# A change to a kernel

A Trainium2 kernel in Tile for eight cores. Each change is traced through the code before it is run; then its result is given, and at the end why.

## The inputs

From the reference program:

~~~python
kernel_name = 'mk_seq_preln_d1_jaxref_r4_206d28'
~~~

The reference program's inputs, by name, type and shape, before any split over the cores:

~~~text
L0_attn_x: bfloat16 [8, 1024, 256]
L0_attn_Wqkv: bfloat16 [256, 768]
L0_attn_Wo: bfloat16 [256, 256]
L0_attn_bo: bfloat16 [256]
L0_ffn_cn_w1: bfloat16 [256, 256]
L0_ffn_cn_b1: bfloat16 [256]
L0_ffn_cn_w2: bfloat16 [256, 128]
L0_ffn_cn_b2: bfloat16 [128]
L0_ffn_cn_w3: bfloat16 [128, 64]
L0_ffn_cn_b3: bfloat16 [64]
L0_ffn_cn_w4: bfloat16 [64, 1]
L0_ffn_cn_b4: bfloat16 [1]
L0_ffn_gc_w1: bfloat16 [256, 128]
L0_ffn_gc_b1: bfloat16 [128]
L0_ffn_gc_w2: bfloat16 [128, 64]
L0_ffn_gc_b2: bfloat16 [64]
L0_ffn_gc_w3: bfloat16 [64, 1]
L0_ffn_gc_b3: bfloat16 [1]
L0_ffn_adaptive_range: bfloat16 [1]
~~~

## The kernel

This version passes the check below. Parts that the changes do not touch are left out, as marked.

~~~python
from contextlib import ExitStack
import ml_dtypes
import numpy as np
from concourse import bass, mybir
from concourse.libnrt import get_dma_mask_from_physical, logical_to_physical_core_id, PhysicalAddress
BF = mybir.dt.bfloat16
F32 = mybir.dt.float32
ACT = mybir.ActivationFunctionType
ALU = mybir.AluOpType
T, C, H, D = 1024, 256, 16, 16
G = 4
EPS = 1e-5
def input_shard_spec():
    return {"L0_attn_x": (("core_a", "core_b", "hbm"), None, None)}
def _constants():
    half = D // 2
    inv = 1.0 / 10000.0 ** (np.arange(half, dtype=np.float64) / half)
    ang = np.arange(T, dtype=np.float64)[None, :] * inv[:, None]
    cos = np.repeat(np.cos(ang), 2, axis=0)
    sin = np.repeat(np.sin(ang), 2, axis=0)
    sin[0::2] *= -1.0
    trig = np.tile(np.concatenate([cos, sin], axis=0), (4, 1))
    bf = ml_dtypes.bfloat16
    return trig.astype(bf), np.eye(128).astype(bf)
def kernel(tc, ins, outs):
# ... lines 26 to 30 left out
    I = {k.replace("L0_", ""): v for k, v in ins.items()}
# ... lines 32 to 36 left out
    ):
# ... lines 38 to 40 left out
        x = cp.tile([128, 8, C], BF, name="x")
        nc.sync.dma_start(out=x[:, 0:4, :], in_=xv[:, 0:4, :])
        wqkv = cp.tile([128, 2, 768], BF, name="wqkv")
        nc.scalar.dma_start(out=wqkv[:], in_=I["attn_Wqkv"][:, :].rearrange("(k p) n -> p k n", p=128))
        eye = cp.tile([128, 128], BF, name="eye")
        nc.sync.dma_start(out=eye[:], in_=eye_d[:, :])
        trig = cp.tile([128, T], BF, name="trig")
        nc.scalar.dma_start(out=trig[:], in_=trig_d[:, :])
        nc.sync.dma_start(out=x[:, 4:8, :], in_=xv[:, 4:8, :])
        def load(key, shape, view):
            t = cp.tile(shape, BF, name="w_" + key)
            nc.sync.dma_start(out=t[:], in_=view)
            return t
# ... lines 54 to 57 left out
        w4 = cp.tile([128, 2], BF, name="w4")
        nc.gpsimd.memset(w4[:], 0.0)
        b3 = cp.tile([128, 1], BF, name="b3")
# ... lines 61 to 76 left out
        wq = cp.tile([128, 2, H, 32], BF, name="wq")
        wk = cp.tile([128, 2, H, 32], BF, name="wk")
        V = cp.tile([128, 8, H, 32], BF, name="V")
        xn = cp.tile([128, 8, C], BF, name="xn")
        xnT = cp.tile([128, 2, T], BF, name="xnT")
        Qa = cp.tile([128, G, T], BF, name="Qa")
        Ka = cp.tile([128, G, T], BF, name="Ka")
        Kr = cp.tile([128, G, T], BF, name="Kr")
        On = cp.tile([128, 8, C], BF, name="On")
        recs = cp.tile([128, 8, H], F32, name="recs")
        OT = cp.tile([128, 2, T], BF, name="OT")
        xb = cp.tile([128, 8, C], F32, name="xb")
        x1 = cp.tile([128, 8, C], F32, name="x1")
        x0 = cp.tile([128, 8, C], BF, name="x0")
        x0T = cp.tile([128, 2, T], BF, name="x0T")
        j0 = cp.tile([128, 8, C], BF, name="j0")
        n0 = cp.tile([128, 8, C], BF, name="n0")
        AB = cp.tile([128, 8, 2 * C], BF, name="AB")
        warm = cp.tile([128, 512], BF, name="warm")
        one = cp.tile([128, 1], BF, name="one")
        nc.gpsimd.memset(one[:], 1.0)
        ones = cp.tile([128, 1], BF, name="ones")
        nc.gpsimd.memset(ones[:], 1.0 / T)
        eps = cp.tile([128, 1], F32, name="eps")
        nc.gpsimd.memset(eps[:], EPS)
        tri = cp.tile([128, 2, 128], BF, name="tri")
        nc.gpsimd.memset(tri[:], 1.0)
        nc.gpsimd.affine_select(
            tri[:], tri[:], pattern=[[0, 2], [1, 128]], compare_op=ALU.is_ge, fill=0.0, base=0, channel_multiplier=-1
        )
        vcopy = nc.vector.tensor_copy
        def ln_stats(src, t0, n):
            mv = wp.tile([128, n, 2], F32, name="bnmv", bufs=3)
            for i in range(n):
                st = wp.tile([128, 6], F32, name="bnst", bufs=3)
                nc.vector.bn_stats(st[:], src[:, t0 + i, :])
                nc.vector.bn_aggr(mv[:, i, :], st[:])
            return mv
        def ln_apply(src, dst, t0, n, mv):
            r = wp.tile([128, n], F32, name="rstd", bufs=3)
            nc.scalar.activation(r[:], mv[:, :, 1], ACT.Ln, bias=eps[:])
            nc.scalar.activation(r[:], r[:], ACT.Exp, scale=-0.5)
            for i in range(n):
                nc.vector.tensor_scalar(
                    dst[:, t0 + i, :], src[:, t0 + i, :], mv[:, i, 0:1], r[:, i : i + 1], ALU.subtract, ALU.mult
                )
        misc_from = [(pp, "misc", 1)]
        I32 = mybir.dt.int32
        def ln_newton(src, dst, t0, n, mv, between={}):
            u = wp.tile([128, n], F32, name="nv", bufs=3)
            nc.vector.tensor_scalar(u[:], mv[:, :, 1], EPS, 0.5, ALU.add, ALU.mult)
            y = wp.tile([128, n], F32, name="ny", bufs=3)
            nc.vector.tensor_scalar(y[:].bitcast(I32), u[:].bitcast(I32), 1, None, ALU.logical_shift_right)
            nc.vector.tensor_scalar(y[:].bitcast(I32), y[:].bitcast(I32), -1, 0x5F3759DF - (1 << 22), ALU.mult, ALU.add)
            t = wp.tile([128, n], F32, name="nt", bufs=3)
            for it in range(2):
                nc.vector.tensor_tensor(t[:], y[:], y[:], ALU.mult)
                if it + 1 in between:
                    between[it + 1]()
                nc.vector.tensor_tensor(t[:], t[:], u[:], ALU.mult)
                nc.vector.scalar_tensor_tensor(y[:], t[:], 1.5, y[:], ALU.subtract, ALU.mult)
            for i in range(n):
                nc.vector.tensor_scalar(
                    dst[:, t0 + i, :], src[:, t0 + i, :], mv[:, i, 0:1], y[:, i : i + 1], ALU.subtract, ALU.mult
                )
        def misc(shape, dt, name):
            pool, tag, bufs = misc_from[0]
            return pool.tile(shape, dt, name=name, tag=tag, bufs=bufs)
        def transposes(src, dstT, t0, n, eng):
            ps = misc([128, 2, n, 128], BF, "tp")
            for i in range(n):
                for k in range(2):
                    nc.tensor.transpose(ps[:, k, i, :], src[:, t0 + i, k * 128 : (k + 1) * 128], eye[:])
            eng(dstT[:, :, t0 * 128 : (t0 + n) * 128], ps[:].rearrange("p k a b -> p k (a b)"))
        def project(w, dst, g, qt, ps):
            sl = slice(qt * 512, (qt + 1) * 512)
            for k in range(2):
                nc.tensor.matmul(
                    ps, w[:, k, 4 * g : 4 * g + 4, :].rearrange("p h d -> p (h d)"), xnT[:, k, sl],
                    start=(k == 0), stop=(k == 1),
                )
            nc.vector.tensor_tensor(dst[:, g, sl], ps, trig[:, sl], ALU.mult)
        swap = [i ^ 16 for i in range(32)]
        def rotate_k(g, c0, w):
            ks = wp.tile([128, 512], BF, name="ks", bufs=2)
            nc.vector.stream_shuffle(ks[:, 0:w], Ka[:, g, c0 : c0 + w], mask=swap)
            nc.vector.tensor_tensor(Kr[:, g, c0 : c0 + w], Ka[:, g, c0 : c0 + w], ks[:, 0:w], ALU.add)
        def project_k(g, qt, ps):
            project(wk, Ka, g, qt, ps)
            rotate_k(g, qt * 512, 512)
        def values(t, n, ps, eng):
            for j in range(n):
                for k in range(2):
                    nc.tensor.matmul(
                        ps[:, j, :], xnT[:, k, (t + j) * 128 : (t + j + 1) * 128], wqkv[:, k, 512:768],
                        start=(k == 0), stop=(k == 1),
                    )
            eng(V[:, t : t + n, :, 0:16], ps.rearrange("p j (h d) -> p j h d", d=16))
        def f_q(g, qt):
            return lambda: project(wq, Qa, g, qt, misc([128, 512], F32, "qp")[:])
        def f_k(g, qt):
            return lambda: project_k(g, qt, misc([128, 512], F32, "kp")[:])
        def f_v(t):
            return lambda: values(t, 2, misc([128, 2, C], F32, "vp")[:], vcopy)
        def units(qt):
            d = 4 * qt
            u = [[(kb, 0, 512, 0)] for kb in range(d)]
            return u + [[(d, 0, 512, 0)], [(d + 1, 128, 384, 0), (d + 3, 384, 128, 384)], [(d + 2, 256, 256, 0)]]
        order = [(0, 0), (1, 0), (0, 1), (1, 1), (2, 0), (3, 0), (2, 1), (3, 1)]
        steps = [(g, qt, u, i) for g, qt in order for i, u in enumerate(units(qt))]
        Ps, Os, osbs = {}, {}, {}
        def scores(s, pair):
            g, qt, unit, _ = steps[s]
            S = sp.tile([128, 2, 512], F32, name="S", tag="S", bufs=3)
            P = wp.tile([128, 2, 512], BF, name="P", bufs=8)
            Ps[s, pair] = P
            for kb, c0, w, off in unit:
                for j in range(2):
                    r = 32 * (2 * pair + j)
                    nc.tensor.matmul(
                        S[:, j, off : off + w],
                        Kr[r : r + 32, g, kb * 128 : (kb + 1) * 128],
                        Qa[r : r + 32, g, qt * 512 + c0 : qt * 512 + 512],
                        start=True, stop=True, skip_group_check=True,
                    )
            width = sum(u[2] for u in unit)
            nc.scalar.activation(P[:, :, 0:width], S[:, :, 0:width], ACT.Exp, scale=D**-0.5)
            for kb, c0, w, off in unit:
                if kb >= 4 * qt and s >= len(steps) - 2:
                    blk = P[:, :, off : off + 128]
                    nc.vector.tensor_tensor(blk, blk, tri[:], ALU.mult)
# ... lines 208 to 213 left out
        def weighted(s):
            g, qt, unit, i = steps[s]
            if i == 0:
                Os[g, qt] = pp.tile([128, 512], F32, name="O", tag="O", bufs=1)
            O = Os[g, qt]
            n = len(units(qt))
            for kb, c0, w, off in unit:
                for pair in range(2):
                    P = Ps[s, pair]
                    for j in range(2):
                        h = 2 * pair + j
                        nc.tensor.matmul(
                            O[32 * h : 32 * h + 32, c0:512], V[:, kb, 4 * g + h, :], P[:, j, off : off + w],
                            start=(i == 0), stop=(i == n - 1), skip_group_check=True,
                            tile_position=(0, 32 * h),
                        )
            return i == n - 1
        def normalize(g, t, osb, n):
            ps = misc([128, n, 4, 32], BF, "ot")
            for i in range(n):
                nc.tensor.transpose(
                    ps[:, i, :, :].rearrange("p h d -> p (h d)"), osb[:, i * 128 : (i + 1) * 128], eye[:]
                )
            rec = recs[:, t : t + n, 4 * g : 4 * g + 4].unsqueeze(3)
            nc.vector.reciprocal(rec, ps[:, :, :, 16:17])
            nc.vector.tensor_tensor(
                On[:, t : t + n, 64 * g : 64 * g + 64].rearrange("p t (h d) -> p t h d", d=16),
                ps[:, :, :, 0:16], rec.to_broadcast([128, n, 4, 16]), ALU.mult,
            )
        def flip(k, t, n, eng):
            ps = misc([128, n, 128], BF, "flip")
            for i in range(n):
                nc.tensor.transpose(ps[:, i, :], On[:, t + i, k * 128 : (k + 1) * 128], eye[:])
            eng(OT[:, k, t * 128 : (t + n) * 128], ps[:].rearrange("p a b -> p (a b)"))
        def finish_group(g, qt):
            osbs[g, qt] = wp.tile([128, 512], BF, name="osb", bufs=2)
            vcopy(osbs[g, qt][:], Os[g, qt][:])
        def out_proj(t, ks, dst):
            ps = misc([128, 2, C], F32, "yp")
            for j in range(2):
                for k in ks:
                    nc.tensor.matmul(
                        ps[:, j, :], OT[:, k, (t + j) * 128 : (t + j + 1) * 128], wo[:, k, :],
                        start=(k == ks[0]), stop=(k == ks[-1]),
                    )
            nc.vector.tensor_tensor(dst[:, t : t + 2, :], ps[:], xb[:, t : t + 2, :], ALU.add)
        def twist(t):
            q = [x0[:, t : t + 2, 64 * m : 64 * m + 64] for m in range(4)]
            z = [j0[:, t : t + 2, 64 * m : 64 * m + 64] for m in range(4)]
            nc.gpsimd.tensor_copy(z[0], q[2])
            nc.gpsimd.tensor_scalar(z[1], q[3], -1.0, None, ALU.mult)
            nc.gpsimd.tensor_scalar(z[2], q[0], -1.0, None, ALU.mult)
            nc.gpsimd.tensor_copy(z[3], q[1])
            nc.vector.tensor_scalar(n0[:, t : t + 2, :], x0[:, t : t + 2, :], -1.0, None, ALU.mult)
        def f_ab(t, eng):
            def go():
                ps = misc([128, 2 * C], F32, "abp")
                for k in range(2):
                    nc.tensor.matmul(
                        ps[:], x0T[:, k, t * 128 : (t + 1) * 128], wAB[:, k, :], start=(k == 0), stop=(k == 1)
                    )
                eng(AB[:, t, :], ps[:])
            return go
        gparts = [cp.tile([128, 2], F32, name=f"gs{i}") for i in range(2)]
        th0 = cp.tile([128, 4], F32, name="th0")
        def gsum(t0):
            ps = misc([128, 2], F32, "gm")
            for t in range(t0, t0 + 4):
                for k in range(2):
                    nc.tensor.matmul(
                        ps[:, k : k + 1], x0[:, t, k * 128 : (k + 1) * 128], ones[:],
                        start=(t == t0 and k == 0), stop=(t == t0 + 3), skip_group_check=True,
                    )
            nc.vector.tensor_copy(gparts[t0 // 4][:], ps[:])
        mvs = {}
        def first_half():
            def stats(t):
                out_proj(t, [0, 1], x1)
                mvs[t] = ln_stats(x1, t, 2)
            def apply(t):
                ln_apply(x1, x0, t, 2, mvs[t])
                twist(t)
            return stats, apply
        for dst, off, copy in ((wk, 256, nc.gpsimd.tensor_copy), (wq, 0, nc.gpsimd.tensor_copy)):
            src = wqkv[:, :, off : off + 256]
            for k in range(2):
                copy(dst[:, k, :, 0:16], src[:, k, :].rearrange("p (h d) -> p h d", d=16))
                s5 = src[:, k, :].rearrange("p (h i two) -> p h i two", i=8, two=2)
                d5 = dst[:, k, :, 16:32].rearrange("p h (i two) -> p h i two", two=2)
                copy(d5[:, :, :, 0], s5[:, :, :, 1])
                copy(d5[:, :, :, 1], s5[:, :, :, 0])
        nc.gpsimd.memset(V[:, :, :, 16:32], 1.0)
        def s_half():
            return sp.tile([128, 2, 512], F32, name="kq0", tag="S", bufs=3)[:, 0, :]
        def rstd(mv, n):
            r = wp.tile([128, n], F32, name="rstd", bufs=3)
            nc.scalar.activation(r[:], mv[:, :, 1], ACT.Ln, bias=eps[:])
            nc.scalar.activation(r[:], r[:], ACT.Exp, scale=-0.5)
            return r
        def shift(mv, r, n):
            nb = wp.tile([128, n], F32, name="nmean", bufs=3)
            nc.vector.scalar_tensor_tensor(nb[:], mv[:, :, 0], -1.0, r[:], ALU.mult, ALU.mult)
            return nb
        def apply_act(t, nb, r, i):
            nc.scalar.activation(
                xn[:, t, :], x[:, t, :], ACT.Identity, bias=nb[:, i : i + 1], scale=r[:, i : i + 1]
            )
        def apply_dve(t, mv, r, i):
            nc.vector.tensor_scalar(
                xn[:, t, :], x[:, t, :], mv[:, i, 0:1], r[:, i : i + 1], ALU.subtract, ALU.mult
            )
        def stats_into(mv, i, t):
            st = wp.tile([128, 6], F32, name="bnst", bufs=3)
            nc.vector.bn_stats(st[:], x[:, t, :])
            nc.vector.bn_aggr(mv[:, i, :], st[:])
        def flip_xn(t, n, dsts):
            for i in range(n):
                for k in range(2):
                    nc.tensor.transpose(dsts[k][:, i * 128 : (i + 1) * 128], xn[:, t + i, k * 128 : (k + 1) * 128], eye[:])
        def s_bf(name):
            return sp.tile([128, 2, 512], BF, name=name, tag="S", bufs=3)
        def start():
# ... lines 336 to 339 left out
            mv = [wp.tile([128, 2, 2], F32, name=f"mv{i}", bufs=1) for i in range(4)]
# ... lines 341 to 374 left out
            project(wq, Qa, 1, 0, pp.tile([128, 512], F32, name="q10", tag="O", bufs=1)[:])
# ... lines 376 to 381 left out
            values(0, 2, pp.tile([128, 2, C], F32, name="v0", tag="O", bufs=1)[:], vcopy)
            scores(2, 1)
            r3 = rstd(mv[3], 2)
            values(2, 2, misc([128, 2, C], F32, "v2")[:], vcopy)
            scores(3, 0)
            scores(3, 1)
            for i in range(2):
                apply_dve(6 + i, mv[3], r3, i)
        sgn = cp.tile([128, 1], F32, name="sgn")
        nc.gpsimd.memset(sgn[0:64, :], 1.0)
        nc.gpsimd.memset(sgn[64:128, :], -1.0)
        wAB = cp.tile([128, 2, 2 * C], BF, name="wAB")
        for k in range(2):
            nc.gpsimd.tensor_copy(wAB[:, k, 0:C], w1[:, k, :])
        nc.gpsimd.tensor_scalar(wAB[:, 0, C:], w1[:, 1, :], sgn[:], -1.0, ALU.mult, ALU.mult)
        nc.gpsimd.tensor_scalar(wAB[:, 1, C:], w1[:, 0, :], sgn[:], None, ALU.mult)
        g3r = cp.tile([64, 128], BF, name="g3r")
        nc.gpsimd.tensor_copy(g3r[:], g3[:].to_broadcast([64, 128]))
        b4h = cp.tile([128, 1], F32, name="b4h")
        nc.gpsimd.tensor_scalar(b4h[:], b4[:], 0.5, None, ALU.mult)
        gb3h = cp.tile([128, 1], F32, name="gb3h")
        nc.gpsimd.tensor_scalar(gb3h[:], gb3[:], 0.5, None, ALU.mult)
        c3 = cp.tile([128, 1], F32, name="c3")
        nc.gpsimd.tensor_scalar(c3[:], ar[:], 0.3, None, ALU.mult)
        c7 = cp.tile([128, 1], F32, name="c7")
        nc.gpsimd.tensor_scalar(c7[:], ar[:], 0.7, None, ALU.mult)
        mine = cp.tile([128, 8, C], BF, name="mine")
        cA = cp.tile([128, 1], F32, name="cA")
        def global_net():
            gm = wp.tile([128, 2], BF, name="gmean")
            nc.vector.tensor_tensor(gm[:], gparts[0][:], gparts[1][:], ALU.add)
            yield "PE", 0.05, 0.0
            ps = misc([128, 1], F32, "gh1")
            for k in range(2):
                nc.tensor.matmul(ps[:], g1[:, k, :], gm[:, k : k + 1], start=(k == 0), stop=(k == 1))
            yield "ACT", 0.15, 0.0
            gh1 = wp.tile([128, 1], BF, name="gh1s")
            nc.scalar.activation(gh1[:], ps[:], ACT.Gelu, bias=gb1[:])
            yield "PE", 0.03, 0.0
            ps = misc([64, 1], F32, "gh2")
            nc.tensor.matmul(ps[:], g2[:], gh1[:], start=True, stop=True)
            yield "ACT", 0.15, 0.0
            gh2 = wp.tile([64, 1], BF, name="gh2s")
            nc.scalar.activation(gh2[:], ps[:], ACT.Gelu, bias=gb2[:])
            yield "PE", 0.03, 0.0
            ps = misc([128, 1], F32, "gh3")
            nc.tensor.matmul(ps[:], g3r[:], gh2[:], start=True, stop=True)
            yield "ACT", 0.15, 0.0
            thg = wp.tile([128, 1], F32, name="thg")
            nc.scalar.activation(thg[:], ps[:], ACT.Tanh, bias=gb3h[:], scale=0.5)
            yield "DVE", 0.15, 0.0
            nc.vector.tensor_scalar(cA[:], thg[:], c7[:], 0.1, ALU.mult, ALU.add)
        chunks = [(0, 4), (4, 2), (6, 2)]
        def net(c, cyc):
            t0, n = chunks[c]
            w, half = 128 * n, 64 * n
            h1 = wp.tile([128, 2, 512], BF, name="h1", bufs=4)
            p1 = (0.11 if cyc else 0.11) * n
            yield "PE", 2 * p1, 0.16 * n if cyc else 0.0
            h1p = []
            for m in range(2):
                ps = fp.tile([128, 512], F32, name="h1p", tag="f", bufs=6)
                h1p.append(ps)
                if cyc == 0:
                    for k in range(2):
                        nc.tensor.matmul(
                            ps[:, 0:w], w1[:, k, m * 128 : (m + 1) * 128], x0T[:, k, t0 * 128 : t0 * 128 + w],
                            start=(k == 0), stop=(k == 1),
                        )
                else:
                    for i in range(n):
                        for q, d in enumerate(state[c, "diag"][i]):
                            nc.tensor.matmul(
                                ps[:, i * 128 : (i + 1) * 128],
                                AB[:, t0 + i, q * C + m * 128 : q * C + (m + 1) * 128], d,
                                start=(q == 0), stop=(q == 1), skip_group_check=True,
                            )
            yield "ACT", 0.3 + 0.22 * n, p1
            for m in range(2):
                nc.scalar.activation(h1[:, m, 0:w], h1p[m][:, 0:w], ACT.Gelu, bias=b1[:, m : m + 1])
            yield "PE", 0.16 * n, 0.08 * n
            ps = fp.tile([128, 512], F32, name="h2p", tag="f", bufs=6)
            for k in range(2):
                nc.tensor.matmul(ps[:, 0:w], w2[:, k, :], h1[:, k, 0:w], start=(k == 0), stop=(k == 1))
            yield "ACT", 0.15 + 0.11 * n, 0.0
            h2 = wp.tile([128, 512], BF, name="h2", bufs=4)
            nc.scalar.activation(h2[:, 0:w], ps[:, 0:w], ACT.Gelu, bias=b2[:])
            yield "PE", 0.08 * n, 0.0
            ps = fp.tile([128, 260], F32, name="h3p", tag="f", bufs=6)
            for j in range(2):
                nc.tensor.matmul(
                    ps[64 * j : 64 * j + 64, 0:half], w3[:], h2[:, j * half : (j + 1) * half], start=True, stop=True,
                    skip_group_check=True, tile_position=(0, 64 * j),
                )
            yield "ACT", 0.15 + 0.055 * n, 0.0
            h3 = wp.tile([128, 256], BF, name="h3", bufs=4)
            nc.scalar.activation(h3[:, 0:half], ps[:, 0:half], ACT.Gelu, bias=b3[:])
            yield "PE", 0.05, 0.0
            for i in range(n // 2):
                nc.tensor.matmul(
                    ps[:, 256 + i : 256 + n : n // 2], h3[:, i * 128 : (i + 1) * 128], w4[:], start=True, stop=True,
                    skip_group_check=True,
                )
            yield "ACT", 0.15, 0.0
            th = th0 if (c, cyc) == (0, 0) else wp.tile([128, n], F32, name=f"th{n}", bufs=4)
            nc.scalar.activation(th[:], ps[:, 256 : 256 + n], ACT.Tanh, bias=b4h[:], scale=0.5)
            state[c, "th"] = th
        def update(c, cyc):
            t0, n = chunks[c]
            def small(name):
                return wp.tile([128, n], F32, name=f"{name}{n}", bufs=4)
            cn = small("cn")
            nc.vector.tensor_scalar(cn[:], state[c, "th"][:], c3[:], cA[:], ALU.mult, ALU.add)
            if cyc == 2:
                for i in range(n):
                    base, js = state[c, "pre"][i]
# ... lines 498 to 512 left out
            for i in range(n):
                dd = []
                for v in vs:
# ... lines 516 to 518 left out
                    d = wp.tile([128, 128], BF, name="diag", bufs=16)
# ... lines 520 to 523 left out
        def prefinal(c):
            t0, n = chunks[c]
            state[c, "pre"] = []
            for i in range(0, n, 2):
                yield "PE", 0.95, 0.0
                js = pp.tile([128, 2, C], F32, name="js", tag=("O", "misc")[i // 2 if c == 0 else c - 1], bufs=1)
                s2 = fp.tile([128, 2, C], F32, name="s2", tag="f", bufs=6)
# ... lines 531 to 540 left out
                base = wp.tile([128, 2, C], F32, name="base", bufs=4)
                nc.vector.tensor_tensor(base[:], s2[:], x1[:, t0 + i : t0 + i + 2, :], ALU.add)
                state[c, "pre"] += [(base[:, j, :], js[:, j, :]) for j in range(2)]
        bad = cp.tile([1, 1], mybir.dt.int32, name="bad")
        DEN_MIN, DEN_MAX = 1e-20, 1e25
        low = cp.tile([128, 8 * H], F32, name="low")
        good = cp.tile([128, 8 * H], BF, name="good")
        def check_ranges():
            r = recs[:].rearrange("p t h -> p (t h)")
            return (
                lambda: nc.vector.tensor_scalar(low[:], r, 1.0 / DEN_MIN, None, ALU.is_le),
                lambda: nc.vector.scalar_tensor_tensor(good[:], r, 1.0 / DEN_MAX, low[:], ALU.is_ge, ALU.mult),
            )
        def count_bad():
            ps = misc([1, 8 * H], F32, "goods")
            nc.tensor.matmul(ps[:], one[:], good[:], start=True, stop=True)
            total = wp.tile([1, 1], F32, name="total", bufs=1)
            nc.vector.reduce_sum(total[:], ps[:], axis=mybir.AxisListType.X)
            nc.vector.tensor_scalar(bad[:], total[:], -1.0, float(128 * 8 * H), ALU.mult, ALU.add)
        def exact_softmax():
# ... lines 561 to 569 left out
            zero = wp.tile([128, 128], BF, name="zero", bufs=1)
# ... lines 571 to 574 left out
            rows = wp.tile([128, 4], F32, name="rows", bufs=1)
# ... lines 576 to 579 left out
            with tc.For_i(0, 8, hint_engines=()) as t:
                top = wp.tile([128, 2, H], F32, name="top", bufs=2)
                with tc.For_i(0, G, hint_engines=()) as g:
                    for j in range(4):
                        qz = wp.tile([128, 128], BF, name="qz", bufs=4)
# ... lines 585 to 597 left out
                neg = wp.tile([128, 128], BF, name="neg", bufs=2)
# ... lines 599 to 604 left out
            O = [pp.tile([128, 512], F32, name="Ox", tag=tag, bufs=1) for tag in ("O", "misc")]
            with tc.For_i(0, G, hint_engines=()) as g:
# ... lines 607 to 610 left out
                with tc.For_i(0, 8, hint_engines=()) as kb:
                    vb = wp.tile([128, 4, 32], BF, name="vb", bufs=2)
                    vcopy(vb[:], V[:, ds(kb, 1), ds(4 * g, 4), :].squeeze(1))
                    kz = wp.tile([128, 4, 128], BF, name="kz", bufs=2)
# ... lines 615 to 618 left out
                    for qt in range(2):
                        qs = slice(qt * 512, qt * 512 + 512)
                        for h in range(4):
# ... lines 622 to 627 left out
                            nc.tensor.matmul(
                                ps[:], pick[:, ds(4 * g + h, 1), :].squeeze(1), maxT[:, qs], start=False, stop=True,
                                skip_group_check=True,
                            )
                            nc.vector.tensor_tensor(
                                ps[:], ps[:], before[:, ds(896 + qt * 512 - kb * 128, 512)], ALU.add
                            )
                            P = wp.tile([128, 512], BF, name="Px", bufs=4)
                            nc.scalar.activation(P[:], ps[:], ACT.Exp, scale=D**-0.5)
                            nc.tensor.matmul(
                                O[qt][r : r + 32, :], vb[:, h, :], P[:],
                                start=False, stop=False, skip_group_check=True, tile_position=(0, r),
                            )
                for qt in range(2):
                    osb = wp.tile([128, 512], BF, name="osb", bufs=2)
                    vcopy(osb[:], O[qt][:])
                    ps = misc([128, 4, 4, 32], BF, "ot")
                    for i in range(4):
                        nc.tensor.transpose(
                            ps[:, i, :, :].rearrange("p h d -> p (h d)"), osb[:, i * 128 : (i + 1) * 128], eye[:]
                        )
                    rec = wp.tile([128, 4, 4, 1], F32, name="recx", bufs=2)
                    nc.vector.reciprocal(rec[:], ps[:, :, :, 16:17])
                    nc.vector.tensor_tensor(
                        On[:, 4 * qt : 4 * qt + 4, ds(64 * g, 64)].rearrange("p t (h d) -> p t h d", d=16),
                        ps[:, :, :, 0:16], rec[:].to_broadcast([128, 4, 4, 16]), ALU.mult,
                    )
            for t in range(8):
                nc.vector.tensor_tensor(xb[:, t, :], x[:, t, :], bo[:], ALU.add)
            sums = wp.tile([128, 8, 2], F32, name="sums", bufs=1)
            with tc.For_i(0, 8, hint_engines=()) as t:
                on = wp.tile([128, C], BF, name="onx", bufs=1)
                vcopy(on[:], On[:, ds(t, 1), :].squeeze(1))
                ot = wp.tile([128, 2, 128], BF, name="otx", bufs=1)
                ps = misc([128, 2, 128], BF, "flip")
                for k in range(2):
                    nc.tensor.transpose(ps[:, k, :], on[:, k * 128 : (k + 1) * 128], eye[:])
                vcopy(ot[:], ps[:])
                ps = misc([128, C], F32, "yp")
                for k in range(2):
                    nc.tensor.matmul(ps[:], ot[:, k, :], wo[:, k, :], start=(k == 0), stop=(k == 1))
                xx = wp.tile([128, 1, C], F32, name="xx", bufs=1)
                nc.vector.tensor_tensor(xx[:], ps[:].unsqueeze(1), xb[:, ds(t, 1), :], ALU.add)
                vcopy(x1[:, ds(t, 1), :], xx[:])
                xt = wp.tile([128, 1, C], BF, name="xt", bufs=1)
                ln_newton(xx, xt, 0, 1, ln_stats(xx, 0, 1))
                vcopy(x0[:, ds(t, 1), :], xt[:])
                ps = misc([128, 2, 128], BF, "tp")
                gm = misc([128, 2], F32, "gm")
                for k in range(2):
                    xk = xt[:, 0, k * 128 : (k + 1) * 128]
                    nc.tensor.transpose(ps[:, k, :], xk, eye[:])
                    nc.tensor.matmul(gm[:, k : k + 1], xk, ones[:], start=True, stop=True, skip_group_check=True)
                vcopy(x0T[:, :, ds(t * 128, 128)], ps[:])
                vcopy(sums[:, ds(t, 1), :].squeeze(1), gm[:])
            for j in range(2):
                nc.vector.reduce_sum(
                    gparts[j][:], sums[:, 4 * j : 4 * j + 4, :].rearrange("p t k -> p k t"), axis=mybir.AxisListType.X
                )
            for t in (0, 2, 4, 6):
                twist(t)
            with tc.For_i(0, 4, hint_engines=()) as t:
                ps = misc([128, 2 * C], F32, "abp")
                for k in range(2):
                    nc.tensor.matmul(
                        ps[:], x0T[:, k, ds(t * 128, 128)], wAB[:, k, :], start=(k == 0), stop=(k == 1)
                    )
                vcopy(AB[:, ds(t, 1), :].squeeze(1), ps[:])
            for _ in net(0, 0):
                pass
        post_stats, post_apply = first_half()
        def f_norm(g, qt):
            return lambda: normalize(g, 4 * qt, osbs[g, qt], 4)
        def f_flip(k, qt):
            return lambda: flip(k, 4 * qt, 4, vcopy)
        def f_part(t):
            return lambda: out_proj(t, [0], xb)
        def f_stats(t):
            return lambda: post_stats(t)
        def f_apply(t):
            return lambda: post_apply(t)
        plan = {
            2: [lambda: transposes(xn, xnT, 4, 4, vcopy)], 3: [f_q(0, 1)], 4: [f_norm(0, 0)], 5: [f_k(0, 1)], 6: [f_v(4)],
            7: [f_norm(1, 0)], 8: [f_v(6)], 9: [f_q(1, 1)], 10: [f_q(2, 0)], 11: [f_k(1, 1)], 12: [f_q(3, 0)],
            14: [f_norm(0, 1)], 15: [f_k(2, 0)], 16: [f_k(3, 0)], 17: [f_k(2, 1)], 18: [f_flip(0, 0)], 19: [f_q(2, 1)],
            21: [f_norm(1, 1)], 22: [f_q(3, 1)],
            23: [f_flip(0, 1)], 24: [f_norm(2, 0)], 25: [f_part(4)], 26: [f_part(6)], 27: [f_norm(3, 0)],
            28: [f_k(3, 1)], 29: [f_flip(1, 0)], 30: [f_stats(0)], 31: [f_stats(2)], 32: [f_apply(0), f_apply(2)],
            34: [f_norm(2, 1)], 35: [lambda: transposes(x0, x0T, 0, 4, vcopy)], 36: [lambda: gsum(0)],
        }
        N = len(steps)
        ET = mybir.EngineType
        sent = [(0, 2), (2, 2), (4, 2), (6, 2)]
        every = [cp.tile([128, 8, n, C], BF, name=f"every{k}") for k, (_, n) in enumerate(sent)]
# ... lines 722 to 725 left out
        with tc.manual_schedule(engines={ET.PE, ET.Activation, ET.DVE, ET.Pool}):
            start()
            for s in range(N + 1):
# ... lines 729 to 731 left out
                if s >= 1:
                    g, qt, unit, _ = steps[s - 1]
                    if weighted(s - 1) and (g, qt) != (G - 1, 1):
                        finish_group(g, qt)
                if 16 <= s < 24:
                    t = s - 16
                    nc.gpsimd.tensor_tensor(xb[:, t, :], x[:, t, :], bo[:], ALU.add)
                for f in plan.get(s, ()):
                    f()
# ... lines 741 to 744 left out
            state = {}
            thread = net(0, 0)
            for _ in range(3):
                next(thread)
            g, qt = G - 1, 1
            osb = wp.tile([128, 512], BF, name="osb", bufs=2)
            for c0 in (0, 256):
                vcopy(osb[:, c0 : c0 + 256], Os[g, qt][:, c0 : c0 + 256])
            for t in (4, 6):
                normalize(g, t, osb[:, (t - 4) * 128 : (t - 2) * 128], 2)
            for t in (4, 6):
                flip(1, t, 2, vcopy)
            for t in (4, 6):
                ps = misc([128, 2, C], F32, "yp")
                for j in range(2):
                    nc.tensor.matmul(
                        ps[:, j, :], OT[:, 1, (t + j) * 128 : (t + j + 1) * 128], wo[:, 1, :], start=True, stop=True
                    )
                for j in range(2):
                    nc.vector.tensor_tensor(x1[:, t + j, :], ps[:, j, :], xb[:, t + j, :], ALU.add)
            for _ in range(4):
                next(thread)
            mv = ln_stats(x1, 4, 4)
            marks = check_ranges()
            ln_newton(x1, x0, 4, 4, mv, dict(zip((1, 2), marks)))
            for _ in thread:
                pass
            for t in range(4):
                f_ab(t, nc.scalar.copy)()
            count_bad()
            gsum(4)
            for t in (4, 6):
                transposes(x0, x0T, t, 2, nc.scalar.copy)
        for t in (4, 6):
            twist(t)
        with tc.If(nc.values_load(bad[0:1, 0:1], min_val=0, max_val=128 * 8 * H) != 0):
            exact_softmax()
        HOP = 0.2
        threads, free = {}, {"PE": 0.0, "ACT": 0.0, "DVE": 0.0}
        def spawn(name, gen, at, bias):
            part = next(gen, None)
            if part:
                threads[name] = [at, gen, part, bias]
        def drain(name):
            if name in threads:
                for _ in threads.pop(name)[1]:
                    pass
        def f_abs(c):
            t0, n = chunks[c]
            for t in range(t0, t0 + n):
                yield "PE", 0.5, 0.0
                ps = misc([128, 2 * C], F32, "abp")
                for k in range(2):
                    nc.tensor.matmul(
                        ps[:], x0T[:, k, t * 128 : (t + 1) * 128], wAB[:, k, :], start=(k == 0), stop=(k == 1)
                    )
                yield "DVE", 0.6, 0.0
                vcopy(AB[:, t, :], ps[:])
        now = [0.0]
        def life(c, first):
            n = chunks[c][1]
            for cyc in range(first, 3):
                if cyc == 1:
                    drain(("ab", c))
                for k, part in enumerate(net(c, cyc)):
                    if k == 1 and cyc == 0:
                        spawn(("ab", c), f_abs(c), now[0], 0.1)
                    if k == (2 if c == 0 else 4) and cyc == 2:
                        spawn(("pre", c), prefinal(c), now[0], 0.3)
                    yield part
                yield "DVE", 0.3 + (0.35 + 0.33 * n if cyc == 1 else 0.163 * n if cyc == 0 else 0.4 * n), 0.0
                if cyc == 2:
                    drain(("pre", c))
                update(c, cyc)
        def common():
            yield from global_net()
            yield "DVE", 1.0, 0.0
            update(0, 0)
            yield from life(0, 1)
        with tc.manual_schedule(engines={ET.PE, ET.Activation, ET.DVE}):
            spawn(0, common(), 0.0, 0.0)
            spawn(1, life(1, 0), 0.0, 0.2)
            spawn(2, life(2, 0), 0.0, 0.3)
            while threads:
                def start_of(name):
                    at, _, (engine, _, lead), bias = threads[name]
                    return max(at + HOP - lead, free[engine])
# ... lines 832 to 842 left out
        def route(arm, rank):
            first = arm.logical - arm.logical % 8
            node = arm.node_id_4 & 1
            src = logical_to_physical_core_id(first + rank, node, trn_type="TRN2")
            dst = logical_to_physical_core_id(first, node, trn_type="TRN2")
            return PhysicalAddress.from_phys(dst), get_dma_mask_from_physical(src, dst)
# ... lines 849 to 870 left out
~~~

## The check

Each version is built for the chip and then run in the instruction-level simulator with its race detector on. The run must end, and the outputs must be finite and agree with the reference within bounds. A version can fail by a data race, a semaphore race, a deadlock, NaN or inf, wrong values, a read of memory that it has not written, or a refusal by the build. The simulator fills memory that was never written with NaN and refuses most reads of bytes that still belong to an earlier tile. Tile gives a tile its slot at its first write; tiles of one tag take their slots in the order in which the code first writes them, while other ready work may be reordered; a deadlock over slots is found when the kernel is built.

## Change 1, to the kernel above

~~~diff
--- before.py
+++ after.py
@@ -122,17 +122,38 @@
                 )
         misc_from = [(pp, "misc", 1)]
         I32 = mybir.dt.int32
-        def ln_newton(src, dst, t0, n, mv, between={}):
+        def newton_steps(src, dst, t0, n, mean, sq):
+            u = wp.tile([128, n], F32, name="nv", bufs=3)
+            nc.vector.tensor_scalar(u[:], sq, 0.5 / C, 0.5 * EPS, ALU.mult, ALU.add)
+            yield
+            y = wp.tile([128, n], F32, name="ny", bufs=3)
+            nc.vector.tensor_scalar(y[:].bitcast(I32), u[:].bitcast(I32), 1, None, ALU.logical_shift_right)
+            yield
+            nc.vector.tensor_scalar(y[:].bitcast(I32), y[:].bitcast(I32), -1, 0x5F3759DF - (1 << 22), ALU.mult, ALU.add)
+            yield
+            t = wp.tile([128, n], F32, name="nt", bufs=3)
+            for _ in range(2):
+                nc.vector.tensor_tensor(t[:], y[:], y[:], ALU.mult)
+                yield
+                nc.vector.tensor_tensor(t[:], t[:], u[:], ALU.mult)
+                yield
+                nc.vector.scalar_tensor_tensor(y[:], t[:], 1.5, y[:], ALU.subtract, ALU.mult)
+                yield
+            for i in range(n):
+                nc.vector.tensor_scalar(
+                    dst[:, t0 + i, :], src[:, t0 + i, :], mean[:, i : i + 1], y[:, i : i + 1],
+                    ALU.subtract, ALU.mult,
+                )
+                yield
+        def ln_newton(src, dst, t0, n, mv):
             u = wp.tile([128, n], F32, name="nv", bufs=3)
             nc.vector.tensor_scalar(u[:], mv[:, :, 1], EPS, 0.5, ALU.add, ALU.mult)
             y = wp.tile([128, n], F32, name="ny", bufs=3)
             nc.vector.tensor_scalar(y[:].bitcast(I32), u[:].bitcast(I32), 1, None, ALU.logical_shift_right)
             nc.vector.tensor_scalar(y[:].bitcast(I32), y[:].bitcast(I32), -1, 0x5F3759DF - (1 << 22), ALU.mult, ALU.add)
             t = wp.tile([128, n], F32, name="nt", bufs=3)
-            for it in range(2):
+            for _ in range(2):
                 nc.vector.tensor_tensor(t[:], y[:], y[:], ALU.mult)
-                if it + 1 in between:
-                    between[it + 1]()
                 nc.vector.tensor_tensor(t[:], t[:], u[:], ALU.mult)
                 nc.vector.scalar_tensor_tensor(y[:], t[:], 1.5, y[:], ALU.subtract, ALU.mult)
             for i in range(n):
@@ -228,18 +249,27 @@
                             tile_position=(0, 32 * h),
                         )
             return i == n - 1
-        def normalize(g, t, osb, n):
+        def normalize(g, t, osb, n, parts=False):
+            steps = normalized(g, t, osb, n)
+            if parts:
+                return steps
+            for _ in steps:
+                pass
+        def normalized(g, t, osb, n):
             ps = misc([128, n, 4, 32], BF, "ot")
             for i in range(n):
                 nc.tensor.transpose(
                     ps[:, i, :, :].rearrange("p h d -> p (h d)"), osb[:, i * 128 : (i + 1) * 128], eye[:]
                 )
             rec = recs[:, t : t + n, 4 * g : 4 * g + 4].unsqueeze(3)
+            yield
             nc.vector.reciprocal(rec, ps[:, :, :, 16:17])
+            yield
             nc.vector.tensor_tensor(
                 On[:, t : t + n, 64 * g : 64 * g + 64].rearrange("p t (h d) -> p t h d", d=16),
                 ps[:, :, :, 0:16], rec.to_broadcast([128, n, 4, 16]), ALU.mult,
             )
+            yield
         def flip(k, t, n, eng):
             ps = misc([128, n, 128], BF, "flip")
             for i in range(n):
@@ -274,7 +304,8 @@
                     )
                 eng(AB[:, t, :], ps[:])
             return go
-        gparts = [cp.tile([128, 2], F32, name=f"gs{i}") for i in range(2)]
+        gpart = cp.tile([128, 2], F32, name="gs0")
+        gm = cp.tile([128, 2], BF, name="gmean")
         th0 = cp.tile([128, 4], F32, name="th0")
         def gsum(t0):
             ps = misc([128, 2], F32, "gm")
@@ -284,7 +315,10 @@
                         ps[:, k : k + 1], x0[:, t, k * 128 : (k + 1) * 128], ones[:],
                         start=(t == t0 and k == 0), stop=(t == t0 + 3), skip_group_check=True,
                     )
-            nc.vector.tensor_copy(gparts[t0 // 4][:], ps[:])
+            if t0:
+                nc.vector.tensor_tensor(gm[:], ps[:], gpart[:], ALU.add)
+            else:
+                nc.vector.tensor_copy(gpart[:], ps[:])
         mvs = {}
         def first_half():
             def stats(t):
@@ -408,8 +442,6 @@
         mine = cp.tile([128, 8, C], BF, name="mine")
         cA = cp.tile([128, 1], F32, name="cA")
         def global_net():
-            gm = wp.tile([128, 2], BF, name="gmean")
-            nc.vector.tensor_tensor(gm[:], gparts[0][:], gparts[1][:], ALU.add)
             yield "PE", 0.05, 0.0
             ps = misc([128, 1], F32, "gh1")
             for k in range(2):
@@ -431,19 +463,22 @@
             nc.scalar.activation(thg[:], ps[:], ACT.Tanh, bias=gb3h[:], scale=0.5)
             yield "DVE", 0.15, 0.0
             nc.vector.tensor_scalar(cA[:], thg[:], c7[:], 0.1, ALU.mult, ALU.add)
+        HOP = 0.2
         chunks = [(0, 4), (4, 2), (6, 2)]
         def net(c, cyc):
             t0, n = chunks[c]
             w, half = 128 * n, 64 * n
             h1 = wp.tile([128, 2, 512], BF, name="h1", bufs=4)
             p1 = (0.11 if cyc else 0.11) * n
-            yield "PE", 2 * p1, 0.16 * n if cyc else 0.0
+            yield "PE", (2 if cyc else 0.5) * p1, 0.16 * n if cyc else 0.0
             h1p = []
             for m in range(2):
                 ps = fp.tile([128, 512], F32, name="h1p", tag="f", bufs=6)
                 h1p.append(ps)
                 if cyc == 0:
                     for k in range(2):
+                        if (m, k) != (0, 0):
+                            yield "PE", 0.5 * p1, HOP
                         nc.tensor.matmul(
                             ps[:, 0:w], w1[:, k, m * 128 : (m + 1) * 128], x0T[:, k, t0 * 128 : t0 * 128 + w],
                             start=(k == 0), stop=(k == 1),
@@ -673,17 +708,15 @@
                 ln_newton(xx, xt, 0, 1, ln_stats(xx, 0, 1))
                 vcopy(x0[:, ds(t, 1), :], xt[:])
                 ps = misc([128, 2, 128], BF, "tp")
-                gm = misc([128, 2], F32, "gm")
+                part = misc([128, 2], F32, "gm")
                 for k in range(2):
                     xk = xt[:, 0, k * 128 : (k + 1) * 128]
                     nc.tensor.transpose(ps[:, k, :], xk, eye[:])
-                    nc.tensor.matmul(gm[:, k : k + 1], xk, ones[:], start=True, stop=True, skip_group_check=True)
+                    nc.tensor.matmul(part[:, k : k + 1], xk, ones[:], start=True, stop=True, skip_group_check=True)
                 vcopy(x0T[:, :, ds(t * 128, 128)], ps[:])
-                vcopy(sums[:, ds(t, 1), :].squeeze(1), gm[:])
-            for j in range(2):
-                nc.vector.reduce_sum(
-                    gparts[j][:], sums[:, 4 * j : 4 * j + 4, :].rearrange("p t k -> p k t"), axis=mybir.AxisListType.X
-                )
+                vcopy(sums[:, ds(t, 1), :].squeeze(1), part[:])
+            nc.vector.reduce_sum(gpart[:], sums[:].rearrange("p t k -> p k t"), axis=mybir.AxisListType.X)
+            vcopy(gm[:], gpart[:])
             for t in (0, 2, 4, 6):
                 twist(t)
             with tc.For_i(0, 4, hint_engines=()) as t:
@@ -750,10 +783,20 @@
             osb = wp.tile([128, 512], BF, name="osb", bufs=2)
             for c0 in (0, 256):
                 vcopy(osb[:, c0 : c0 + 256], Os[g, qt][:, c0 : c0 + 256])
-            for t in (4, 6):
-                normalize(g, t, osb[:, (t - 4) * 128 : (t - 2) * 128], 2)
+            steps = [normalize(g, t, osb[:, (t - 4) * 128 : (t - 2) * 128], 2, parts=True) for t in (4, 6)]
+            for _ in range(2):
+                for step in steps:
+                    next(step)
+            next(thread)
+            for step in steps:
+                next(step)
+            mark_low, mark_good = check_ranges()
+            mark_low()
             for t in (4, 6):
                 flip(1, t, 2, vcopy)
+            mark_good()
+            sums, sqs = [wp.tile([128, 4], F32, name=f"ln{i}", bufs=1) for i in range(2)]
+            means = wp.tile([128, 4], F32, name="ln2", bufs=1)
             for t in (4, 6):
                 ps = misc([128, 2, C], F32, "yp")
                 for j in range(2):
@@ -761,25 +804,42 @@
                         ps[:, j, :], OT[:, 1, (t + j) * 128 : (t + j + 1) * 128], wo[:, 1, :], start=True, stop=True
                     )
                 for j in range(2):
-                    nc.vector.tensor_tensor(x1[:, t + j, :], ps[:, j, :], xb[:, t + j, :], ALU.add)
-            for _ in range(4):
-                next(thread)
-            mv = ln_stats(x1, 4, 4)
-            marks = check_ranges()
-            ln_newton(x1, x0, 4, 4, mv, dict(zip((1, 2), marks)))
+                    i = t - 4 + j
+                    nc.vector.scalar_tensor_tensor(
+                        x1[:, t + j, :], ps[:, j, :], 1.0, xb[:, t + j, :], ALU.mult, ALU.add,
+                        accum_out=sums[:, i : i + 1],
+                    )
+                    nc.vector.tensor_scalar(means[:, i : i + 1], sums[:, i : i + 1], 1.0 / C, None, ALU.mult)
+                    square = wp.tile([128, C], BF, name="square", bufs=2)
+                    nc.scalar.activation(
+                        square[:], x1[:, t + j, :], ACT.Square, bias=means[:, i : i + 1], scale=-1.0,
+                        accum_out=sqs[:, i : i + 1],
+                    )
+            next(thread)
+            next(thread)
+            count_bad()
+            lns = [newton_steps(x1, x0, t, 2, means[:, t - 4 : t - 2], sqs[:, t - 4 : t - 2]) for t in (4, 6)]
+            for which in (0, 0, 0, 0, 1, 0, 1, 0, 1, 0, 1, 0, 1, 0, 1, 0, 1, 1, 1, 1):
+                next(lns[which], None)
+            abs_ = [f_ab(t, nc.scalar.copy) for t in range(4)]
+            abs_[0]()
+            next(thread)
+            next(thread)
+            abs_[1]()
+            next(thread)
+            next(thread)
+            abs_[2]()
             for _ in thread:
                 pass
-            for t in range(4):
-                f_ab(t, nc.scalar.copy)()
-            count_bad()
+            abs_[3]()
+            wrong = nc.values_load(bad[0:1, 0:1], min_val=0, max_val=128 * 8 * H)
             gsum(4)
             for t in (4, 6):
                 transposes(x0, x0T, t, 2, nc.scalar.copy)
         for t in (4, 6):
             twist(t)
-        with tc.If(nc.values_load(bad[0:1, 0:1], min_val=0, max_val=128 * 8 * H) != 0):
+        with tc.If(wrong != 0):
             exact_softmax()
-        HOP = 0.2
         threads, free = {}, {"PE": 0.0, "ACT": 0.0, "DVE": 0.0}
         def spawn(name, gen, at, bias):
             part = next(gen, None)
~~~

### Trace

1. The diff, hunk by hunk.
 - `newton_steps`: new generator, `wp` tags `nv`, `ny`, `nt`; writes `dst[:, t0 + i, :]`.
 - `ln_newton`: loses `between`.
 - `normalize`/`normalized`: split into three parts; `misc` tile `ot`, `recs`, `On`.
 - `gparts` becomes `gpart` plus `gm` in `cp`; `gsum` writes `gpart` for t0 = 0 and `gm` for t0 = 4.
 - `global_net`: no longer adds; reads `gm`.
 - `HOP` moves up; `net` at cycle 0 yields between its four matmuls.
 - `exact_softmax`: local `gm` becomes `part`; all eight sums go to `gpart`, copied to `gm`.
 - Tail of the main schedule: interleaved normalizes, early range marks, sums through `accum_out`, squares on ScalarE, two Newton generators, `f_ab` between net stages, `values_load` moved up as `wrong`.

2. Names. Does `steps = [normalize(...)...]` in the kernel scope break `scores` and `weighted`, which index `steps[s]`? `N = len(steps)` is taken earlier, and both are last called in the loop over s, before the rebinding. `normalize` has a local `steps`. `HOP` is bound before `net` runs. `exact_softmax` assigns its own `sums` and now reads the outer `gm`. These bindings hold.

3. Slots of the interleaved normalizes. Pass one of `for _ in range(2)` writes `ot` for t = 4 and then `ot` for t = 6; pass two issues both reciprocals; the products follow `next(thread)`. With one `misc` slot, the second transposes would wait for the first product, which sits behind the second reciprocal on VectorE. Is there one slot here? `misc_from` is a mutable list, and `exact_softmax` keeps `O[1]` in tag `"misc"` while calling `misc(..., "ot")` before copying `O[1]`, so the pool has been switched by then. Lines 741 to 744 are left out and precede the first use of `fp` here. The printed lines do not decide this one; the passing structure favours a wider tag.

4. Net thread. Cycle 0 now stops before matmul 1, before matmuls 2, 3 and 4, then before the Gelus. The three early `next` calls issue w1 matmuls (0,0) and (0,1). The call between reciprocals and products issues (1,0). Two calls after the squares issue (1,1) and both Gelus. Then two calls give h2 matmul and Gelu, two give h3 matmul and Gelu, and the final loop gives w4 and Tanh into `th0`. Every stage is issued once, in order. `h1p[0]` and `h1p[1]` stay live over the flips and projections, but the other tiles there are released by readers issued before the later tiles are written.

5. Range marks. `mark_low` reads `recs` after both final reciprocals; `mark_good` reads `low` after its write. `count_bad` reads `good`, and `values_load` follows it. Tile tracks these dependencies. The value is not altered by `exact_softmax` before the test.

6. Sums and squares. `scalar_tensor_tensor(x1, ps, 1.0, xb, mult, add, accum_out=sums[:, i:i+1])` has one PSUM tensor input and one SBUF input, which the Trainium skill's PSUM page allows for VectorE. Mean is sum / 256. Square of (mean − x) summed gives 256 · variance, and `sq · 0.5/C + 0.5·EPS` equals the old `u`. The Trainium skill's ScalarE page gives ACTIVATE as `func(scale * in + bias)` with an accumulator output. Columns i = 0..3 are all written before `lns` reads them.

7. Newton arithmetic. Each round computes (t − 1.5)·y, so the sign flips twice and ends positive. The final line subtracts the mean and multiplies by y. The formula matches `ln_newton`.

8. How many parts does `newton_steps` have with n = 2? Yields in order: after `u` (1), after the shift (2), after the multiply-add (3), three in the first round (4 to 6), three in the second (7 to 9), after the apply for i = 0 (10), after the apply for i = 1 (11). An instruction is issued by the `next` that reaches its yield, so eleven calls are needed per generator.

9. How many calls does the driver make? `(0, 0, 0, 0, 1, 0, 1, 0, 1, 0, 1, 0, 1, 0, 1, 0, 1, 1, 1, 1)` has 20 entries. Zeros: four, then one in each of six pairs, giving 10. Ones: six in the pairs, then four, giving 10. First trip: generator 0 issues `u`. Middle trip, entry 9: generator 1 issues its third part, the multiply-add. Last zero, entry 16: generator 0's tenth call, the apply for i = 0, writing `x0[:, 4, :]`. Last entry: generator 1's tenth call, writing `x0[:, 6, :]`.

10. Are the generators resumed later? Nothing printed after the loop touches `lns`. So the applies for `x0[:, 5, :]` and `x0[:, 7, :]` are never emitted. Other writers of `x0`: `f_apply(0)` and `f_apply(2)` cover t = 0..3, and `exact_softmax` writes under `tc.If(wrong != 0)`, later. No printed writer covers blocks 5 and 7.

11. Readers of those blocks. `gsum(4)` runs t = 4..7 and passes `x0[:, 5, k * 128 : ...]` as the stationary operand. `transposes(x0, x0T, 4, 2, ...)` reads `src[:, 4 + 1, ...]`, and the call for t = 6 reads block 7. `twist(4)` reads `x0[:, 4:6, ...]`. `x0` is its own named tile in `cp`, so these bytes are unwritten and hold the simulator's NaN. The first such access is the `gsum(4)` matmul at t = 5.

12. `exact_softmax` change: `gpart` gets the sum over eight tiles and `gm` its copy, which equals the full mean. Its left-out lines are not judged.

13. Weighing. The slot question in step 3 rests on unseen lines. The missing eleventh call is certain on every schedule. The forecast is a read of never-written `x0` blocks 5 and 7, with NaN following into `gm`, `x0T` and the outputs.

Verdict before the run: it reads memory that it has not written, or goes out of bounds (chance of passing: 4 in 100).

### Result

The version read memory that it had not written, or went out of bounds.

~~~text
concourse.bass_interp.WorkerFailure: Worker process crashed during simulation: 1 (exit code 1), 2 (exit code 1), 3 (exit code 1), 4 (exit code 1), 5 (exit code 1), 6 (exit code 1), 7 (exit code 1), 8 (exit code 1)
Worker 1 raised RuntimeError: Attempt to read data for sbuf tensor x0_166 (id: 40) accessed memory that's partially uninitialized
(The other workers' errors are in this exception's `raised`, and on stderr.)
~~~

## Trying a fix

Steps 8 to 10 hold. Worker 1's message names `x0_166` (id 40), the tile `x0`, as partially uninitialized. Each generator in `lns` gets 10 of its 11 calls, so blocks 5 and 7 stay unwritten. A repair must supply one more entry for each generator.

~~~diff
--- before.py
+++ after.py
@@ -820,5 +820,5 @@
             count_bad()
             lns = [newton_steps(x1, x0, t, 2, means[:, t - 4 : t - 2], sqs[:, t - 4 : t - 2]) for t in (4, 6)]
-            for which in (0, 0, 0, 0, 1, 0, 1, 0, 1, 0, 1, 0, 1, 0, 1, 0, 1, 1, 1, 1):
+            for which in (0, 0, 0, 0, 1, 0, 1, 0, 1, 0, 1, 0, 1, 0, 1, 0, 1, 0, 1, 1, 1, 1):
                 next(lns[which], None)
             abs_ = [f_ab(t, nc.scalar.copy) for t in range(4)]
~~~

The tuple now has 22 entries: four zeros, seven pairs of 1 and 0, and four ones, so each generator gets 11 calls and `x0[:, 5, :]` and `x0[:, 7, :]` are written before `gsum(4)`. No tile is added. The build already passed with this structure. A fault in values or ordering, hidden by the early stop, remains possible, for instance in the `accum_out` sums or the early `values_load`, but the printed arithmetic agrees. Chance of passing: 87 in 100.

The patched version passed the check.

The pass confirms the missing calls as the fault, and shows that the interleaved normalizes, the `accum_out` sums and the early `values_load` pass together; none was tested alone, and the patched version was not run on a chip. The patch cures the fault and gives up nothing of the change. "A repair must supply one more entry for each generator" is too strong: draining both generators in `lns` after the loop would also issue the missing writes.

## Why change 1 failed

The rule that decides is that every byte is written before it is read; it comes from the check and the message. Before the change `ln_newton` ran its whole apply loop over four blocks in one call, so no write of `x0` depended on a count of calls. A chip would be harmed too: the code shows that, unless `exact_softmax` runs, the normalization never runs for blocks 5 and 7, so leftover SBUF bytes would enter the results (not run).

The trace in hindsight. Steps 8 to 10 decided it, and their counts hold. Step 13 is false in "with NaN following into `gm`, `x0T` and the outputs": the simulator refused a read of `x0`, so this run shows no NaN travelling on. Step 11's "The first such access is the `gsum(4)` matmul at t = 5" holds in the order of the code; the simulator need not meet the reads in that order, since the engines run apart, and the message names no reader. Step 3 rested on left-out lines; the patched version, which differs from the failing one in the driver tuple alone, shows that the interleaved normalizes build without a slot deadlock.

To carry over. When straight-line code becomes generators stepped by a hand-written tuple, count the yields before the last write, add one (here ten and one), and compare that with each generator's entries, especially where no final drain follows: a missing call raises nothing, and `next(..., None)` hides a surplus one.
